# Attention kernel: which engine issues the copies of the negated row maxima into the stacked query rows

A Trainium2 kernel in raw Bass, reviewed for correctness before it was run.

## The reference

~~~python
import numpy as np
import jax
import jax.numpy as jnp
def _softmax(x, axis=-1):
    return jax.nn.softmax(x, axis=axis)
def _gelu(x):
    return jax.nn.gelu(x, approximate=True)
def _silu(x):
    return jax.nn.silu(x)
def _sigmoid(x):
    return jax.nn.sigmoid(x)
def _layernorm(x, axis=-1, eps=1e-05):
    m = jnp.mean(x, axis=axis, keepdims=True)
    v = jnp.var(x, axis=axis, keepdims=True)
    return (x - m) / jnp.sqrt(v + eps)
def _scatter_add(tgt, idx, src, axis=0):
    return tgt.at[idx].add(src)
def _segment_sum(src, seg, n):
    return jax.ops.segment_sum(src, seg, n)
kernel_name = 'mk_seq_postln_d1_jaxref_r4_a786d5'
def setup_inputs(seed: int=0):
    np.random.seed(seed)
    _w = jnp.asarray
    def _L0_attn_setup():
        import jax, jax.numpy as jnp
        import numpy as np
        B, N, E, H = (2, 512, 256, 16)
        D = E // H
        LN_EPS = 1e-05
        key = jax.random.key(seed)
        k1, k2 = jax.random.split(key)
        x = jax.random.normal(k1, (B, N, E), dtype=jnp.float32)
        gamma = jnp.ones((E,), dtype=jnp.float32)
        beta = jnp.zeros((E,), dtype=jnp.float32)
        w_qkv = jax.random.normal(k2, (3 * E, E), dtype=jnp.float32) * E ** (-0.5)
        return {'x': x, 'gamma': gamma, 'beta': beta, 'w_qkv': w_qkv}
    _L0_attn_in = _L0_attn_setup()
    def _L0_ffn_setup():
        import jax, jax.numpy as jnp
        import numpy as np
        D_IN, D_HID = (256, 1024)
        def _ternary(key, shape):
            return jax.random.randint(key, shape, -1, 2).astype(jnp.float32)
        def _tlin(x, w, s):
            return jnp.einsum('bsi,oi->bso', x, w) * s
        key = jax.random.key(seed)
        ks = jax.random.split(key, 12)
        inv = lambda fan: 1.0 / np.sqrt(fan).astype(np.float32)
        return {'x': jax.random.normal(ks[0], (4, 512, D_IN), dtype=jnp.float32), 'w1_w': _ternary(ks[1], (D_HID, D_IN)), 'w1_s': jax.random.uniform(ks[2], (D_HID,), dtype=jnp.float32) * inv(D_IN), 'w2_w': _ternary(ks[3], (D_HID, D_IN)), 'w2_s': jax.random.uniform(ks[4], (D_HID,), dtype=jnp.float32) * inv(D_IN), 'h1_w': _ternary(ks[5], (D_HID, D_HID)), 'h1_s': jax.random.uniform(ks[6], (D_HID,), dtype=jnp.float32) * inv(D_HID), 'h2_w': _ternary(ks[7], (D_HID, D_HID)), 'h2_s': jax.random.uniform(ks[8], (D_HID,), dtype=jnp.float32) * inv(D_HID), 'w3_w': _ternary(ks[9], (D_IN, D_HID)), 'w3_s': jax.random.uniform(ks[10], (D_IN,), dtype=jnp.float32) * inv(D_HID)}
    _L0_ffn_in = _L0_ffn_setup()
    _d = {'L0_attn_x': _L0_attn_in['x'], 'L0_attn_gamma': _L0_attn_in['gamma'], 'L0_attn_beta': _L0_attn_in['beta'], 'L0_attn_w_qkv': _L0_attn_in['w_qkv'], 'L0_ffn_w1_w': _L0_ffn_in['w1_w'], 'L0_ffn_w1_s': _L0_ffn_in['w1_s'], 'L0_ffn_w2_w': _L0_ffn_in['w2_w'], 'L0_ffn_w2_s': _L0_ffn_in['w2_s'], 'L0_ffn_h1_w': _L0_ffn_in['h1_w'], 'L0_ffn_h1_s': _L0_ffn_in['h1_s'], 'L0_ffn_h2_w': _L0_ffn_in['h2_w'], 'L0_ffn_h2_s': _L0_ffn_in['h2_s'], 'L0_ffn_w3_w': _L0_ffn_in['w3_w'], 'L0_ffn_w3_s': _L0_ffn_in['w3_s']}
    _x0 = _d['L0_attn_x']
    _d['L0_attn_x'] = jax.random.normal(jax.random.fold_in(jax.random.key(seed), 1), (1, 4096, 256), dtype=_x0.dtype)
    del _x0
    return _d
def reference(L0_attn_x, L0_attn_gamma, L0_attn_beta, L0_attn_w_qkv, L0_ffn_w1_w, L0_ffn_w1_s, L0_ffn_w2_w, L0_ffn_w2_s, L0_ffn_h1_w, L0_ffn_h1_s, L0_ffn_h2_w, L0_ffn_h2_s, L0_ffn_w3_w, L0_ffn_w3_s):
    def _L0_attn_ref(x, gamma, beta, w_qkv):
        import jax, jax.numpy as jnp
        import numpy as np
        B, N, E, H = (2, 512, 256, 16)
        D = E // H
        LN_EPS = 1e-05
        b, n, e = x.shape
        h, d = (H, E // H)
        mu = jnp.mean(x, axis=-1, keepdims=True)
        var = jnp.mean(jnp.square(x - mu), axis=-1, keepdims=True)
        xn = (x - mu) * jax.lax.rsqrt(var + LN_EPS) * gamma + beta
        qkv = jnp.einsum('bne,fe->bnf', xn, w_qkv)
        q, k, v = jnp.split(qkv, 3, axis=-1)
        def to_heads(t):
            return t.reshape(b, n, h, d).transpose(0, 2, 1, 3)
        q = to_heads(q) * d ** (-0.5)
        k = to_heads(k)
        v = to_heads(v)
        sim = jnp.einsum('bhqd,bhkd->bhqk', q, k)
        causal_mask = jnp.triu(jnp.ones((n, n), dtype=bool), k=1)
        neg = -jnp.finfo(sim.dtype).max
        sim = jnp.where(causal_mask, neg, sim)
        attn = jax.nn.softmax(sim, axis=-1)
        out = jnp.einsum('bhqk,bhkd->bhqd', attn, v)
        return out.transpose(0, 2, 1, 3).reshape(b, n, h * d)
    def _L0_ffn_ref(x, w1_w, w1_s, w2_w, w2_s, h1_w, h1_s, h2_w, h2_s, w3_w, w3_s):
        import jax, jax.numpy as jnp
        import numpy as np
        D_IN, D_HID = (256, 1024)
        def _ternary(key, shape):
            return jax.random.randint(key, shape, -1, 2).astype(jnp.float32)
        def _tlin(x, w, s):
            return jnp.einsum('bsi,oi->bso', x, w) * s
        h = jax.nn.silu(_tlin(x, w1_w, w1_s)) * _tlin(x, w2_w, w2_s)
        h = jax.nn.gelu(_tlin(h, h1_w, h1_s), approximate=False)
        h = jax.nn.gelu(_tlin(h, h2_w, h2_s), approximate=False)
        return _tlin(h, w3_w, w3_s)
    x = L0_attn_x
    x = _layernorm(x + _L0_attn_ref(x, L0_attn_gamma, L0_attn_beta, L0_attn_w_qkv), axis=-1)
    x = _layernorm(x + _L0_ffn_ref(x, L0_ffn_w1_w, L0_ffn_w1_s, L0_ffn_w2_w, L0_ffn_w2_s, L0_ffn_h1_w, L0_ffn_h1_s, L0_ffn_h2_w, L0_ffn_h2_s, L0_ffn_w3_w, L0_ffn_w3_s), axis=-1)
    return x
_drawn_inputs = setup_inputs
def setup_inputs(seed=0):
    import zlib
    import numpy as np
    out = dict(_drawn_inputs(seed))
    spreads = {'L0_attn_gamma': (1.0, 0.2), 'L0_attn_beta': (0.0, 0.1)}
    factors = {'L0_ffn_w1_w': 8.0,
     'L0_ffn_w1_s': 8.0,
     'L0_ffn_w2_w': 8.0,
     'L0_ffn_w2_s': 8.0,
     'L0_ffn_h1_w': 8.0,
     'L0_ffn_h1_s': 8.0,
     'L0_ffn_h2_w': 8.0,
     'L0_ffn_h2_s': 8.0,
     'L0_ffn_w3_w': 8.0,
     'L0_ffn_w3_s': 8.0}
    for name, (base, spread) in spreads.items():
        noise = np.random.default_rng([zlib.crc32(name.encode()), seed]).standard_normal(out[name].shape)
        drawn = base * np.exp(spread * noise) if base else spread * noise
        out[name] = jnp.asarray(drawn.astype(out[name].dtype))
    for name, factor in factors.items():
        out[name] = (out[name] * factor).astype(out[name].dtype)
    return out
~~~

## The kernel before

This version passed the check below.

Parts that the change does not touch are left out, as marked.

~~~python
import concourse.bass as bass
from concourse import mybir
from contextlib import ExitStack
fp32 = mybir.dt.float32
fp32r = mybir.dt.float32r
bf16 = mybir.dt.bfloat16
int32 = mybir.dt.int32
ALU = mybir.AluOpType
ACT = mybir.ActivationFunctionType
AX = mybir.AxisListType
S, E, H, FF = 4096, 256, 16, 1024
D = E // H
P = 128
EC, FC = E // P, FF // P
QB = 512
NJ = S // QB
TI = QB // P
G, GH = 4, 4
GE = GH * D
LOW_BITS = 12
WC = 2048
EPS = 1e-5
MASK = -1e30
VW = 32
ROWS = 4 * D
MROW = P - 2
NST, NMX, NPB = 3, 3, 2
AV_AFTER = 2
NQ = 4
def tiles_of(j):
    return TI * (j + 1)
TBASE = [sum(tiles_of(i) for i in range(j)) for j in range(NJ + 1)]
NT = TBASE[NJ]
# ... lines 34 to 37 left out
NEXT = NJ
def units_of(J):
    return GH * TI * (J % NJ + 1)
class Plan:
    def __init__(self, steps, preps, maxima):
        self.steps, self.preps, self.maxima = steps, preps, maxima
        self.base = {J: sum(units_of(i) for i in maxima if i < J) for J in maxima}
        ahead = [(J, n) for J in maxima for n in range(units_of(J))]
        self.work, at = {}, 0
        for j in steps:
            for t in range(tiles_of(j)):
                self.work[j, t] = ([], [])
        for j in steps:
            T = tiles_of(j)
# ... lines 52 to 54 left out
            for t in range(T):
                upto = begin + (goal - begin) * max(0, min(t + 1, stop) - first) // (stop - first)
                self.work[j, t][0].extend(ahead[at:upto])
                for J, n in ahead[at:upto]:
                    if n == units_of(J) - 1:
                        self.work[j, t][1].append(("max", J))
                if t == ACC_AT and j > 0:
                    self.work[j, t][1].append(("acc", j - 1))
# ... lines 63 to 67 left out
        self.rest = ahead[at:]
        self.misc = [(kind, J) for J in preps if not preps[J] for kind in ("qk", "v")]
        if not steps:
            self.misc += [("max", J) for J in maxima]
        for _, passes in self.work.values():
            self.misc += passes
        if steps:
            self.misc.append(("acc", NJ - 1))
    def prep_count(self, J):
        return 1 + list(self.preps).index(J)
    def max_count(self, J):
        return 1 + self.maxima.index(J)
ACC_AT = 1
LEAD = [20, 10, 8, 8, 8, 8, 0, GH * TI * 3]
STOP = [0, 0, 0, 0, 0, 0, 3, 0]
NEXT_MAX_AT = 11
WITHIN = {J: (J - 3, 2) for J in range(3, NJ)}
START = Plan([], {NEXT: None, NEXT + 1: None, NEXT + 2: None}, [NEXT, NEXT + 1])
GROUP = Plan(range(NJ), {**WITHIN, NEXT: (NJ - 1, 5), NEXT + 1: (NJ - 1, 9), NEXT + 2: (NJ - 1, 13)},
             list(range(2, NEXT + 2)))
LAST = Plan(range(NJ), WITHIN, list(range(2, NJ)))
def block_kernel(nc, x, gamma, beta, wqkv, w1, s1, w2, s2, h1w, h1s, h2w, h2s, w3, s3, out):
    with ExitStack() as ctx:
        def sb(name, shape, dt=fp32):
            return ctx.enter_context(nc.sbuf_tensor(name, shape, dt))
# ... lines 93 to 96 left out
        banks = [ctx.enter_context(nc.psum_tensor(f"bank{i}", [P, 512], fp32)) for i in range(8)]
        with ExitStack() as own:
            def sba(name, shape, dt=fp32):
                return own.enter_context(nc.sbuf_tensor(name, shape, dt))
            xnT = sba("xnT", [P, EC, S])
            KS = sba("KS", [P, GH, S], fp32r)
            QS = sba("QS", [P, NQ, GH, QB], fp32r)
            V = sba("V", [P, S // P, GH, VW])
            qscale = sba("qscale", [P, 1])
            mask = sba("mask", [P, P], bf16)
            ident16 = sba("ident16", [P, P], bf16)
            normalise(nc, x, gamma, beta, xres, ident, eps, xnT, KS, QS, V, qscale, mask, ident16, banks)
            attend(nc, wqkv, xres, ident, xnT, KS, QS, V, qscale, mask, ident16, banks,
                   (w1, w2, h1w, h2w, w3), low_bits)
        inexact = nc.values_load(low_bits[0:1, 0:1], min_val=0, max_val=2 ** LOW_BITS - 1)
# ... lines 112 to 121 left out
def normalise(nc, x, gamma, beta, xres, ident, eps, xnT, KS, QS, V, qscale, mask, ident16, banks):
    with ExitStack() as ctx:
        def sem(name):
            return ctx.enter_context(nc.semaphore(name))
        def sb(name, shape, dt=fp32):
            return ctx.enter_context(nc.sbuf_tensor(name, shape, dt))
# ... lines 128 to 153 left out
        def _(pool):
# ... lines 155 to 167 left out
            pool.memset(V[:, :, :, D:D + 1], 1.0).then_inc(consts, 1)
            pool.wait_ge(consts, 5)
            pool.memset(KS[ROWS:P, :, :].bitcast(fp32), 0.0).then_inc(zeroed, 1)
            pool.wait_ge(zeroed, 5)
            pool.memset(QS[ROWS:P, :, :, :].bitcast(fp32), 0.0).then_inc(zeroed, 1)
            pool.wait_ge(zeroed, 6)
            low = KS[P - 32:P, :, :]
            pool.affine_select(out=low, in_=low.bitcast(fp32), compare_op=ALU.is_gt, fill=1.0, base=MROW - (P - 32),
                               pattern=[[0, GH], [0, S]], channel_multiplier=-1).then_inc(consts, 1)
        @block.scalar
        def _(act):
            act.wait_ge(const_load, 32)
            def deviation(c):
                act.wait_ge(stat_done, 2 * TI * (c + 1))
                act.activation(std[:, :, :], mv[:, :, 1:2], ACT.Sqrt, bias=eps[:, :]).then_inc(std_done, 1)
            act.wait_ge(consts, 1)
            deviation(0)
            for c in range(NJ):
                if c < NJ - 1:
                    deviation(c + 1)
                for f in range(EC):
                    act.wait_ge(xnt_ready, EC * c + f + 1)
                    act.activation(xnT[:, f, QB * c:QB * (c + 1)], banks[(EC * c + f) % 4][:, :], ACT.Identity,
                                   scale=gb[:, 0, f:f + 1], bias=gb[:, 1, f:f + 1]).then_inc(xnt_done, 1)
        @block.vector
        def _(dve):
            for c in range(NJ):
                base = 2 * TI * c
                dve.wait_ge(x_load[c], 16)
                for i in range(TI):
                    dve.bn_stats(stats[:, i, :], xres[:, TI * c + i, :]).then_inc(stat_done, 1)
                dve.wait_ge(stat_done, base + TI)
                for i in range(TI):
                    dve.bn_aggr(mv[:, i, :], stats[:, i, :]).then_inc(stat_done, 1)
                dve.wait_ge(std_done, c + 1)
                dve.reciprocal(rstd[:, :, :], std[:, :, :]).then_inc(rstd_done, 1)
                dve.wait_ge(rstd_done, c + 1)
                if c >= 2:
                    dve.wait_ge(xnt_ready, EC * (c - 1))
                for i in range(TI):
                    dve.tensor_scalar(xn[:, c % 2, i, :], xres[:, TI * c + i, :], mv[:, i, 0:1], rstd[:, i, :],
                                      ALU.subtract, ALU.mult).then_inc(xn_done, 1)
            dve.wait_ge(consts, 2)
            dve.tensor_copy(ident16[:, :], ident[:, :]).then_inc(cast_done, 1)
        @block.tensor
        def _(pe):
            pe.wait_ge(consts, 2)
            for c in range(NJ):
                pe.wait_ge(xn_done, TI * (c + 1))
                for f in range(EC):
                    n = EC * c + f
                    if n >= 4:
                        pe.wait_ge(xnt_done, n - 3)
                    for i in range(TI):
                        last = pe.transpose(banks[n % 4][:, P * i:P * (i + 1)],
                                            xn[:, c % 2, i, P * f:P * (f + 1)], ident[:, :])
                    last.then_inc(xnt_ready, 1)
def attend(nc, wqkv, xres, ident, xnT, KS, QS, V, qscale, mask, ident16, banks, ff_weights, low_bits):
    with ExitStack() as ctx:
        sems = []
        def sem(name):
            sems.append(ctx.enter_context(nc.semaphore(name)))
            return sems[-1]
        def sb(name, shape, dt=fp32):
            return ctx.enter_context(nc.sbuf_tensor(name, shape, dt))
        PR = sb("PR", [P, NPB, GH, QB])
        wg = sb("wg", [P, EC, 3 * GE])
        qk_hi = sb("qk_hi", [P, QB], fp32r)
        qk_lo = sb("qk_lo", [P, QB], fp32r)
        acc_sb = sb("acc_sb", [P, QB])
        pm = sb("pm", [P, GH * TI, NJ])
        rowmax = sb("rowmax", [P, GH * TI])
        mneg = sb("mneg", [P, 2, GH * TI], fp32r)
        mrow = sb("mrow", [2 * GH * TI, P], fp32r)
        recip = sb("recip", [P, TI, GH, 1])
        attn = sb("attn", [P, TI, GH, D])
        low_row = sb("low_row", [1, P])
        low_part = sb("low_part", [P, 1])
        low_max = sb("low_max", [P, 1], int32)
        chunks = [xnT[:, 0, WC * slot:WC * (slot + 1)].bitcast(int32) for slot in range(2)]
        ored = xnT[:, 1, 0:WC].bitcast(int32)
        ST, MX, ACC, MISC = banks[0:NST], banks[NST:NST + NMX], banks[6], banks[7]
        wg_load = sem("wg_load")
        qk_ready = sem("qk_ready")
        hi_done = sem("hi_done")
        lo_done = sem("lo_done")
        stacked = sem("stacked")
        v_ready = sem("v_ready")
        v_done = sem("v_done")
        mx_ready = sem("mx_ready")
        mx_done = sem("mx_done")
        rowmax_done = sem("rowmax_done")
        mneg_hi = sem("mneg_hi")
        mneg_done = sem("mneg_done")
        mt_ready = sem("mt_ready")
        mrow_done = sem("mrow_done")
        max_stacked = sem("max_stacked")
        st_ready = sem("st_ready")
        exp_done = sem("exp_done")
        av_done = sem("av_done")
        acc_done = sem("acc_done")
        at_ready = sem("at_ready")
        recip_done = sem("recip_done")
        attn_done = sem("attn_done")
        res_done = sem("res_done")
        first_chunk = sem("first_chunk")
        chunk_load = [sem(f"chunk_load{i}") for i in range(2)]
        or_done = sem("or_done")
        row_load = sem("row_load")
        def st_count(j, t, h):
            return GH * (TBASE[j] + t) + h + 1
        before_last = GH * TBASE[NJ - 1]
        ST_LAST = [ST[(before_last + s) % NST] for s in range(NST)] + [MX[0]]
        def st_bank(j, t, h):
            n = st_count(j, t, h) - 1
            return ST_LAST[(n - before_last) % len(ST_LAST)] if j == NJ - 1 else ST[n % NST]
        def mx_bank(plan, J, n):
            v = plan.base[J] + n
            return MX[1 + v % (NMX - 1)] if plan.steps and J >= NEXT else MX[v % NMX]
        def tile_count(j, t):
            return TBASE[j] + t + 1
        def weight_chunks():
            for w in ff_weights:
                r = WC // w.shape[1]
                for at in range(0, w.shape[0], P * r):
                    yield w[at:at + P * r, :].rearrange("(p r) f -> p (r f)", r=r).bitcast(int32)
        n_chunks = len(list(weight_chunks()))
        def program(g, plan):
            block = ctx_g.enter_context(nc.Block())
            @block.sync
            def _(sp):
                def load_weights():
                    if NJ - 1 in plan.preps:
                        sp.wait_ge(v_ready, plan.prep_count(NJ - 1))
                    sp.dma_start(wg[:, :, :], wqkv[bass.ds(g + 1, 1), :, :].rearrange("o p (c f) -> p (o c) f", c=EC))\
                      .then_inc(wg_load, 16)
                def stack(j, part, rows_q, rows_k):
                    for r in rows_q:
                        for h in range(GH):
                            sp.dma_start(QS[r * D:(r + 1) * D, j % NQ, h, :].bitcast(fp32),
                                         part[h * D:(h + 1) * D, :].bitcast(fp32)).then_inc(stacked, 16)
                    for r in rows_k:
                        for h in range(GH):
                            sp.dma_start(KS[r * D:(r + 1) * D, h, QB * j:QB * (j + 1)].bitcast(fp32),
                                         part[GE + h * D:GE + (h + 1) * D, :].bitcast(fp32)).then_inc(stacked, 16)
                def stack_block(J):
                    sp.wait_ge(hi_done, plan.prep_count(J))
                    stack(J % NJ, qk_hi, (0, 2), (0, 1))
                    sp.wait_ge(lo_done, plan.prep_count(J))
                    stack(J % NJ, qk_lo, (1, 3), (2, 3))
                def stack_max(J):
                    j = J % NJ
                    sp.wait_ge(mrow_done, plan.max_count(J))
                    for part in range(2):
                        sp.dma_start(QS[MROW + part:MROW + part + 1, j % NQ, :, :].bitcast(fp32),
                                     mrow[part * GH * TI:(part + 1) * GH * TI, :].bitcast(fp32)).then_inc(max_stacked, 16)
                if not plan.steps:
                    load_weights()
                    for J in plan.preps:
                        stack_block(J)
                    for J in plan.maxima:
                        stack_max(J)
                for j in plan.steps:
                    for t in range(tiles_of(j)):
                        if (j, t) == (NJ - 3, 0) and NEXT in plan.preps:
                            load_weights()
                        for kind, J in plan.work[j, t][1]:
                            if kind == "qk":
                                stack_block(J)
                            if kind == "max":
                                stack_max(J)
                if plan is LAST:
                    sp.wait_ge(v_ready, plan.prep_count(NJ - 1))
                    for n, chunk in enumerate(weight_chunks()):
                        if n == 0:
                            sp.dma_start(ored, chunk).then_inc(first_chunk, 16)
                            continue
                        if n >= 3:
                            sp.wait_ge(or_done, n - 2)
                        sp.dma_start(chunks[n % 2], chunk).then_inc(chunk_load[n % 2], 16)
                    sp.wait_ge(or_done, n_chunks + 2)
                    sp.dma_start(low_row[:, :], low_part[:, :]).then_inc(row_load, 16)
                if NEXT in plan.preps:
                    sp.wait_ge(wg_load, 16)
                sp.wait_ge(stacked, 16 * 32 * len(plan.preps))
                sp.wait_ge(max_stacked, 32 * len(plan.maxima))
            @block.scalar
            def _(act):
                def high_part(J):
                    count = plan.prep_count(J)
                    act.wait_ge(qk_ready, count)
                    if count > 1:
                        act.wait_ge(stacked, 16 * 32 * (count - 1))
                    act.activation(qk_hi[:, :], MISC[:, :], ACT.Copy, scale=qscale[:, :]).then_inc(hi_done, 1)
                def copy_v(J):
                    j, count = J % NJ, plan.prep_count(J)
                    act.wait_ge(v_ready, count)
                    act.activation(V[:, TI * j:TI * (j + 1), :, 0:D],
                                   MISC[:, 0:TI * GE].rearrange("p (i h d) -> p i h d", i=TI, h=GH),
                                   ACT.Copy).then_inc(v_done, 1)
                def copy_max(J):
                    count = plan.max_count(J)
                    act.wait_ge(mt_ready, count)
                    if count > 1:
                        act.wait_ge(max_stacked, 32 * (count - 1))
                    act.activation(mrow[:, :], MISC[0:2 * GH * TI, 0:P], ACT.Copy).then_inc(mrow_done, 1)
                def copy_acc(j):
                    act.wait_ge(av_done, tile_count(j, tiles_of(j) - 1))
                    if j >= 1:
                        act.wait_ge(at_ready, j)
                    act.activation(acc_sb[:, :], ACC[:, :], ACT.Copy).then_inc(acc_done, 1)
                if not plan.steps:
                    for J in plan.preps:
                        high_part(J)
                        copy_v(J)
                    for J in plan.maxima:
                        copy_max(J)
                for j in plan.steps:
                    for t in range(tiles_of(j)):
                        off = max(0, P * (t - TI * j))
                        for h in range(GH):
                            act.wait_ge(st_ready, st_count(j, t, h))
                            if h == 0 and tile_count(j, t) > NPB:
                                act.wait_ge(av_done, tile_count(j, t) - NPB)
                            act.activation(PR[:, t % NPB, h, off:QB], st_bank(j, t, h)[:, off:QB], ACT.Exp)\
                               .then_inc(exp_done, 1)
                        if t == 0 and j > 0:
                            copy_acc(j - 1)
                        for kind, J in plan.work[j, t][1]:
                            if kind != "acc":
                                {"qk": high_part, "v": copy_v, "max": copy_max}[kind](J)
                if plan.steps:
                    copy_acc(NJ - 1)
            @block.vector
            def _(dve):
                def split(J):
                    count = plan.prep_count(J)
                    dve.wait_ge(hi_done, count)
                    if count > 1:
                        dve.wait_ge(stacked, 16 * 32 * (count - 1))
                    dve.scalar_tensor_tensor(out=qk_lo[:, :], in0=MISC[:, :], scalar=qscale[:, :],
                                             in1=qk_hi[:, :].bitcast(fp32), op0=ALU.mult, op1=ALU.subtract)\
                       .then_inc(lo_done, 1)
                def maximum(J, n):
                    h, i, c, width = max_unit(J % NJ, n)
                    v = plan.base[J] + n
                    dve.wait_ge(mx_ready, v + 1)
                    dve.reduce_max(pm[:, h * TI + i, c:c + 1], mx_bank(plan, J, n)[:, 0:width], AX.X)\
                       .then_inc(mx_done, 1)
                def row_maximum(J):
                    j, count = J % NJ, plan.max_count(J)
                    dve.wait_ge(mx_done, plan.base[J] + units_of(J))
                    dve.tensor_reduce(rowmax[:, :], pm[:, :, 0:j + 1], axis=AX.X, op=ALU.max).then_inc(rowmax_done, 1)
                    dve.wait_ge(rowmax_done, count)
                    if count > 1:
                        dve.wait_ge(mt_ready, count - 1)
                    dve.tensor_scalar(mneg[:, 0, :], rowmax[:, :], -1.0, None, ALU.mult).then_inc(mneg_hi, 1)
                    dve.wait_ge(mneg_hi, count)
                    dve.scalar_tensor_tensor(out=mneg[:, 1, :], in0=rowmax[:, :], scalar=-1.0,
                                             in1=mneg[:, 0, :].bitcast(fp32), op0=ALU.mult, op1=ALU.subtract)\
                       .then_inc(mneg_done, 1)
                def attention_out(j):
                    dve.wait_ge(at_ready, j + 1)
                    sums = MISC[:, :].rearrange("p (i h w) -> p i h w", i=TI, h=GH)
                    dve.reciprocal(recip[:, :, :, :], sums[:, :, :, D:D + 1]).then_inc(recip_done, 1)
                    dve.wait_ge(recip_done, j + 1)
                    dve.tensor_tensor(attn[:, :, :, :], sums[:, :, :, 0:D],
                                      recip[:, :, :, :].broadcast_to([P, TI, GH, D]), ALU.mult).then_inc(attn_done, 1)
                    dve.wait_ge(attn_done, j + 1)
                    own = xres[:, TI * j:TI * (j + 1), bass.ds(g * GE, GE)]
                    dve.tensor_tensor(own, own, attn[:, :, :, :].rearrange("p i h d -> p i (h d)"), ALU.add)\
                       .then_inc(res_done, 1)
                def test_weights():
                    dve.wait_ge(first_chunk, 16)
                    for n in range(1, n_chunks):
                        dve.wait_ge(chunk_load[n % 2], 16 * ((n + 1) // 2))
                        if n >= 2:
                            dve.wait_ge(or_done, n - 1)
                        dve.tensor_tensor(ored, ored, chunks[n % 2], ALU.bitwise_or).then_inc(or_done, 1)
                    dve.wait_ge(or_done, n_chunks - 1)
                    dve.tensor_scalar(ored, ored, 2 ** LOW_BITS - 1, None, ALU.bitwise_and).then_inc(or_done, 1)
                    dve.wait_ge(or_done, n_chunks)
                    dve.tensor_reduce(low_max[:, :], ored, axis=AX.X, op=ALU.max).then_inc(or_done, 1)
                    dve.wait_ge(or_done, n_chunks + 1)
                    dve.tensor_copy(low_part[:, :], low_max[:, :]).then_inc(or_done, 1)
                    dve.wait_ge(row_load, 16)
                    dve.tensor_reduce(low_bits[:, :], low_row[:, :], axis=AX.X, op=ALU.max).then_inc(or_done, 1)
                    dve.wait_ge(or_done, n_chunks + 3)
                if not plan.steps:
                    for J in plan.preps:
                        split(J)
                    for J, n in plan.rest:
                        maximum(J, n)
                        if n == units_of(J) - 1:
                            row_maximum(J)
                for j in plan.steps:
                    for t in range(tiles_of(j)):
                        units, passes = plan.work[j, t]
                        for J, n in units:
                            maximum(J, n)
                            if n == units_of(J) - 1:
                                row_maximum(J)
                        for kind, J in passes:
                            if kind == "acc":
                                attention_out(J)
                            if kind == "qk":
                                split(J)
                if plan is LAST:
                    test_weights()
                if plan.steps:
                    attention_out(NJ - 1)
            @block.tensor
            def _(pe):
                def misc_free(kind, j):
                    at = plan.misc.index((kind, j))
                    if at == 0:
                        return
                    kind, j = plan.misc[at - 1]
                    if kind == "qk":
                        pe.wait_ge(lo_done, plan.prep_count(j))
                    if kind == "v":
                        pe.wait_ge(v_done, plan.prep_count(j))
                    if kind == "max":
                        pe.wait_ge(mrow_done, plan.max_count(j))
                    if kind == "acc":
                        pe.wait_ge(attn_done, j + 1)
                def project_qk(J):
                    j = J % NJ
                    if J == NEXT:
                        pe.wait_ge(wg_load, 16)
                    misc_free("qk", J)
                    for c in range(EC):
                        last = pe.matmul(MISC[:, :], wg[:, c, 0:2 * GE], xnT[:, c, QB * j:QB * (j + 1)],
                                         start=(c == 0), stop=(c == EC - 1))
                    last.then_inc(qk_ready, 1)
                def project_v(J):
                    j = J % NJ
                    misc_free("v", J)
                    for i in range(TI):
                        at = QB * j + P * i
                        for c in range(EC):
                            last = pe.matmul(MISC[:, GE * i:GE * (i + 1)], xnT[:, c, at:at + P],
                                             wg[:, c, 2 * GE:3 * GE], start=(c == 0), stop=(c == EC - 1))
                    last.then_inc(v_ready, 1)
                def maximum(J, n):
                    j = J % NJ
                    h, i, c, width = max_unit(j, n)
                    v = plan.base[J] + n
                    if n == 0 and J in plan.preps:
                        pe.wait_ge(stacked, 16 * 32 * plan.prep_count(J))
                    if plan.steps and J >= NEXT:
                        pe.wait_ge(mx_done, v if n == 0 and J == NEXT else v - NMX + 2)
                    elif v >= NMX:
                        pe.wait_ge(mx_done, v - NMX + 1)
                    diagonal = c == j
                    bank = mx_bank(plan, J, n)
                    last = pe.matmul(bank[:, 0:width], QS[0:MROW, j % NQ, h, P * i:P * (i + 1)],
                                     KS[0:MROW, h, QB * c:QB * c + width], start=True, stop=not diagonal)
                    if diagonal:
                        last = pe.matmul(bank[:, width - P:width], ident16[:, :], mask[:, :],
                                         start=False, stop=True)
                    last.then_inc(mx_ready, 1)
                def transpose_max(J):
                    misc_free("max", J)
                    pe.wait_ge(mneg_done, plan.max_count(J))
                    pe.transpose(MISC[0:2 * GH * TI, 0:P], mneg[:, :, :].rearrange("p a n -> p (a n)").bitcast(fp32),
                                 ident[:, :]).then_inc(mt_ready, 1)
                def score(j, t, h):
                    off = max(0, P * (t - TI * j))
                    if t == 0 and h == 0 and j in plan.maxima:
                        pe.wait_ge(max_stacked, 32 * plan.max_count(j))
                    count = st_count(j, t, h)
                    if count == before_last + NST + 1:
                        pe.wait_ge(mx_done, plan.base[NJ - 1] + units_of(NJ - 1))
                    elif count > before_last + NST:
                        pe.wait_ge(exp_done, count - NST - 1)
                    elif count > NST:
                        pe.wait_ge(exp_done, count - NST)
                    diagonal = t >= TI * j
                    last = pe.matmul(st_bank(j, t, h)[:, off:QB], KS[:, h, P * t:P * (t + 1)],
                                     QS[:, j % NQ, h, off:QB], start=True, stop=not diagonal)
                    if diagonal:
                        last = pe.matmul(st_bank(j, t, h)[:, off:off + P], mask[:, :], ident16[:, :],
                                         start=False, stop=True)
                    last.then_inc(st_ready, 1)
                def product(j, t):
                    off = max(0, P * (t - TI * j))
                    if t == 0:
                        if j >= 1:
                            pe.wait_ge(acc_done, j)
                        if j in plan.preps:
                            pe.wait_ge(v_done, plan.prep_count(j))
                    pe.wait_ge(exp_done, st_count(j, t, GH - 1))
                    for h in range(GH):
                        last = pe.matmul(ACC[VW * h:VW * (h + 1), off:QB], V[:, t, h, :], PR[:, t % NPB, h, off:QB],
                                         start=(t == 0), stop=(t == tiles_of(j) - 1))
# ... lines 564 to 579 left out
                for j in plan.steps:
                    for t in range(tiles_of(j)):
                        units, passes = plan.work[j, t]
                        for h in range(GH):
                            score(j, t, h)
                            for J, n in units[len(units) * h // GH:len(units) * (h + 1) // GH]:
                                maximum(J, n)
                            if h == AV_AFTER and last_tile:
                                product(*last_tile)
                        last_tile = j, t
                        for kind, J in passes:
                            {"qk": project_qk, "v": project_v, "max": transpose_max, "acc": transpose_acc}[kind](J)
                if plan.steps:
                    product(*last_tile)
# ... lines 594 to 603 left out
def feed_forward_exact(nc, w1, s1, w2, s2, h1w, h1s, h2w, h2s, w3, s3, out, xres, ident, eps, banks):
    with ExitStack() as ctx:
        sems = []
        def sem(name, kept=False):
            s = ctx.enter_context(nc.semaphore("e_" + name))
# ... lines 609 to 611 left out
        def sb(name, shape, dt=fp32):
            return ctx.enter_context(nc.sbuf_tensor("e_" + name, shape, dt))
        NB = 4
        NR, NTMP = 6, 4
        RING, TB = banks[0:NR], banks[6:8]
        UNITS = 3 * FC
        NS = 2 * TI
        NY = 3 * TI
# ... lines 620 to 664 left out
        def program(b):
# ... lines 666 to 812 left out
            def _(pe):
# ... lines 814 to 820 left out
                for T in range(NB):
                    for o in range(FC):
# ... lines 823 to 826 left out
                        for w, at in ((w1_sb, 0), (w2_sb, 1)):
                            for c in range(EC):
                                if o == 0 and at == 0:
                                    pe.wait_ge(x1t_lo, EC * T + c + 1)
                                for part in range(2):
                                    last = pe.matmul(RING[2 * (o % 3) + at][:, :], w[:, c, P * o:P * (o + 1)],
                                                     x1T[:, part, c, :], start=(c == 0 and part == 0),
                                                     stop=(c == EC - 1 and part == 1))
                        last.then_inc(glu_ready, 1)
                    for n in range(2 * FC):
# ... lines 837 to 842 left out
                        for c in range(FC):
                            if o == 0:
                                pe.wait_ge(parts_done, unit(T, FC * layer) + c + 1)
                            for part in range(2):
                                last = pe.matmul(RING[(4 + n) % NR][:, :], w[:, c, P * o:P * (o + 1)],
                                                 hid[:, (T + layer) % 2, part, c, :], start=(c == 0 and part == 0),
                                                 stop=(c == FC - 1 and part == 1))
                        last.then_inc(hid_ready, 1)
                    if T < NB - 1:
                        transpose_x1(T + 1)
                    pe.wait_ge(gelu_done, 2 * FC * T + FC + TI + 2)
                    for c in range(FC):
                        pe.wait_ge(parts_done, unit(T, 2 * FC) + c + 1)
                        for i in range(TI):
                            for part in range(2):
                                last = pe.matmul(RING[2 + i][:, 0:E], hid[:, T % 2, part, c, P * i:P * (i + 1)],
                                                 w3_sb[:, c, :], start=(c == 0 and part == 0),
                                                 stop=(c == FC - 1 and part == 1))
                    last.then_inc(y_ready, 1)
        with ExitStack() as ctx_l:
# ... lines 863 to 880 left out
def feed_forward(nc, w1, s1, w2, s2, h1w, h1s, h2w, h2s, w3, s3, out, xres, ident, eps, banks):
    with ExitStack() as ctx:
        sems = []
        def sem(name, kept=False):
            s = ctx.enter_context(nc.semaphore(name))
# ... lines 886 to 888 left out
        def sb(name, shape, dt=fp32):
            return ctx.enter_context(nc.sbuf_tensor(name, shape, dt))
# ... lines 891 to 911 left out
        NR = 6
        RING, TB = banks[0:NR], banks[6:8]
        NS, NY = 2 * TI, 3 * TI
# ... lines 915 to 934 left out
        def program(b):
# ... lines 936 to 1034 left out
            def _(pe):
# ... lines 1036 to 1043 left out
                for T in range(2):
# ... lines 1045 to 1055 left out
                    for layer in range(2):
                        w = (h1_sb, h2_sb)[layer]
                        for o in range(FC):
# ... lines 1059 to 1061 left out
                            for c in range(FC):
                                if layer == 0 and o == 0:
                                    pe.wait_ge(glu_done, FC * T + max(c, NR - 1) + 1)
                                if layer == 1 and o == 0:
                                    pe.wait_ge(gelu_done, 2 * FC * T + c + 1)
# ... lines 1067 to 1071 left out
                    for i in range(TI):
                        for c in range(FC):
                            if i == 0:
                                pe.wait_ge(gelu_done, 2 * FC * T + FC + max(c, TI + 1) + 1)
                            last = pe.matmul(RING[2 + i][:, 0:E], hid[:, 2, c, P * i:P * (i + 1)], w3_sb[:, c, :],
                                             start=(c == 0), stop=(c == FC - 1))
# ... lines 1078 to 1095 left out
_OUTS = [((1, S, E), "float32")]
def kernel(**inputs):
# ... lines 1098 to 1116 left out
    for name, a in laid.items():
        a = _np.ascontiguousarray(a)
        arrays[f"in_{name}_dram"] = a
        args.append(nc.dram_tensor(f"in_{name}_dram", a.shape, _mybir.dt.from_np(a.dtype), kind="ExternalInput").ap())
    for i, (shape, dtype) in enumerate(_OUTS):
        args.append(nc.dram_tensor(f"out_{i}_dram", shape, _mybir.dt.from_np(_np.dtype(dtype)), kind="ExternalOutput").ap())
# ... lines 1123 to 1126 left out
~~~

## The change

The row maxima, transposed into `mrow`, have to reach rows 126 and 127 of `QS` before the scores of their query block run. The copies used to be queued on the sync engine, behind its stacking transfers and its waits. The change lets ScalarE, which writes `mrow`, wait for its own copy to finish and issue the two DMAs itself. This saves a hop between engines and keeps these small transfers out of the sync queue's order.

~~~diff
--- before.py
+++ after.py
@@ -314,29 +314,19 @@
                     sp.wait_ge(hi_done, plan.prep_count(J))
                     stack(J % NJ, qk_hi, (0, 2), (0, 1))
                     sp.wait_ge(lo_done, plan.prep_count(J))
                     stack(J % NJ, qk_lo, (1, 3), (2, 3))
-                def stack_max(J):
-                    j = J % NJ
-                    sp.wait_ge(mrow_done, plan.max_count(J))
-                    for part in range(2):
-                        sp.dma_start(QS[MROW + part:MROW + part + 1, j % NQ, :, :].bitcast(fp32),
-                                     mrow[part * GH * TI:(part + 1) * GH * TI, :].bitcast(fp32)).then_inc(max_stacked, 16)
                 if not plan.steps:
                     load_weights()
                     for J in plan.preps:
                         stack_block(J)
-                    for J in plan.maxima:
-                        stack_max(J)
                 for j in plan.steps:
                     for t in range(tiles_of(j)):
                         if (j, t) == (NJ - 3, 0) and NEXT in plan.preps:
                             load_weights()
                         for kind, J in plan.work[j, t][1]:
                             if kind == "qk":
                                 stack_block(J)
-                            if kind == "max":
-                                stack_max(J)
                 if plan is LAST:
                     sp.wait_ge(v_ready, plan.prep_count(NJ - 1))
                     for n, chunk in enumerate(weight_chunks()):
                         if n == 0:
@@ -370,8 +360,13 @@
                     act.wait_ge(mt_ready, count)
                     if count > 1:
                         act.wait_ge(max_stacked, 32 * (count - 1))
                     act.activation(mrow[:, :], MISC[0:2 * GH * TI, 0:P], ACT.Copy).then_inc(mrow_done, 1)
+                    act.wait_ge(mrow_done, count)
+                    for part in range(2):
+                        act.dma_start(QS[MROW + part:MROW + part + 1, J % NJ % NQ, :, :].bitcast(fp32),
+                                      mrow[part * GH * TI:(part + 1) * GH * TI, :].bitcast(fp32))\
+                           .then_inc(max_stacked, 16)
                 def copy_acc(j):
                     act.wait_ge(av_done, tile_count(j, tiles_of(j) - 1))
                     if j >= 1:
                         act.wait_ge(at_ready, j)
~~~

## The check

The check is the build for the chip, then a run in the instruction-level simulator with its race detector on. The run must end, and the outputs must be finite and agree with the reference within bounds. The ways it can end:

A. it passes
B. a data race: two accesses to the same memory (SBUF, PSUM or DRAM) that nothing orders, a PSUM bank conflict among them
C. a semaphore race: a wait that different increments can meet, or an increment or clear that is not ordered with a wait and can change what the wait sees
D. deadlock or hang: instructions wait on each other for ever, whether the build finds the cycle, the simulator stops, or the run times out
E. NaN or inf turns up in an output or on the way
F. wrong values: finite, but they differ from the reference by more than the check allows
G. a read of memory that was never written or still holds another tile's data, or an access out of bounds
H. the build refuses the kernel: no space, an operand or instruction that the hardware rules do not allow, or a check of the builder such as low-precision accumulation
I. the chip stops the program with an error

## The review, before the run

The change moves two DMAs per maximum from the sync stream to the end of `copy_max` on ScalarE. The risks are the read of `mrow`, its reuse, the overwrite of `QS` rows 126 and 127, the count on `max_stacked`, and any order that the removed sync waits gave to other transfers.

**`mrow`, write then read.** The activation increments `mrow_done`. The new `act.wait_ge(mrow_done, count)` stands between it and the DMAs, so the DMAs do not rely on queue order. `count` is `plan.max_count(J)`, and one increment comes per maximum, so the value is exact.

**`mrow`, reuse.** The next activation still waits `act.wait_ge(max_stacked, 32 * (count - 1))`. Both DMAs of the previous maximum must have landed, so at most one pair is in flight. A later pair cannot fill an earlier threshold.

**`QS` rows 126 and 127.** `J % NJ % NQ` groups as `(J % NJ) % NQ`, the old slot. The earlier readers of the slot are the scores of the block four before. J = 4..7 are prepared at step J-3, tile 2, so block J-4 has been scored on PE. NEXT and NEXT+1 are prepared in step 7 and use slots 0 and 1, last scored in steps 4 and 5. `transpose_max` follows those matmuls in PE order, and ScalarE waits `mt_ready`. The old path reached the DMAs through the same `mt_ready`.

**Other accesses to `QS`.** `maximum` reads `QS[0:MROW]`, rows 0 to 125. `stack` writes rows 0 to 63. The Pool memset is in an earlier function's block. None meets the DMAs.

**The consumer.** `score` waits `max_stacked` for `32 * plan.max_count(j)` when `j in plan.maxima`. For j = 0 and 1 the copies belong to the preceding program. The sync stream still ends with `sp.wait_ge(max_stacked, 32 * len(plan.maxima))`: 64 in START, 256 in GROUP and 192 in LAST. Each maximum adds 32, so the counts match. All increments are seen before the block ends, which also covers reuse of the semaphores in the next program.

**Order lost on sync.** This deserves the least trust, because sync may now run ahead of maxima it used to wait for.
- `stack_block` still waits `hi_done` and `lo_done`. ScalarE runs `high_part` after any earlier `copy_max` in its stream, and `qk_ready` orders it after the old PE reads of `QS` and `KS`.
- `load_weights` waits `v_ready` for block 7 before it overwrites `wg`. PE is the only reader, and `project_v` is its last read.
- In LAST the weight chunks overwrite `xnT`. The wait on `v_ready` for block 7 follows the last projection that reads `xnT`. Passing that point before the maxima are done exposes nothing, since the maxima do not touch `xnT`.

**Deadlock.** ScalarE's new wait depends only on its own activation, which needs `mt_ready` as before. PE's wait in `score(J, 0, 0)` needs a `copy_max(J)` placed in an earlier tile. The exponentials before it need only scores PE has already issued, plus `av_done` of two tiles back. No cycle appears. In START the order is all preparations and then the maxima on both engines.

**Build and shapes.** The source [16, 128] and destination [1, 4, 512] both hold 2048 elements, with the access patterns that built before. Both sides are bitcast to fp32, so there is no cast. The Trainium skill's page "DMA: Bandwidth & Descriptors" lists ScalarE beside sync as an issuer of hardware-generated DMAs. Partition starts 126 and 16 are unchanged.

**Numerics.** The same bytes go to the same place, so no value changes.

Chances: A 94%, B 2%, C 1%, D 1%, E 0.3%, F 0.7%, G 0.3%, H 0.5%, I 0.2%.

Forecast: A

## The result

The version passed the check.

## An earlier try

An earlier version of this change failed with a semaphore race:

~~~text
SemaphoreRace: Pool (I-7445) drains, which waits for semaphore $123 k_stacked to reach 2816, the software DGE's count for the DMAs it queued on it, but the semaphore is at 2048 after being decremented or cleared without a dma_reset: on hardware Pool is still waiting (dma_reset the semaphore before clearing it).
~~~

From that version to this one:

~~~diff
--- before.py
+++ after.py
@@ -246,19 +246,18 @@
         low_max = sb("low_max", [P, 1], int32)
         chunks = [xnT[:, 0, WC * slot:WC * (slot + 1)].bitcast(int32) for slot in range(2)]
         ored = xnT[:, 1, 0:WC].bitcast(int32)
         ST, MX, ACC, MISC = banks[0:NST], banks[NST:NST + NMX], banks[6], banks[7]
         wg_load = sem("wg_load")
         qk_ready = sem("qk_ready")
         hi_done = sem("hi_done")
         lo_done = sem("lo_done")
         stacked = sem("stacked")
-        k_stacked = sem("k_stacked")
         v_ready = sem("v_ready")
         v_done = sem("v_done")
         mx_ready = sem("mx_ready")
         mx_done = sem("mx_done")
         rowmax_done = sem("rowmax_done")
         mneg_hi = sem("mneg_hi")
         mneg_done = sem("mneg_done")
         mt_ready = sem("mt_ready")
         mrow_done = sem("mrow_done")
@@ -296,70 +295,65 @@
         def program(g, plan):
             block = ctx_g.enter_context(nc.Block())
             @block.sync
             def _(sp):
                 def load_weights():
                     if NJ - 1 in plan.preps:
                         sp.wait_ge(v_ready, plan.prep_count(NJ - 1))
                     sp.dma_start(wg[:, :, :], wqkv[bass.ds(g + 1, 1), :, :].rearrange("o p (c f) -> p (o c) f", c=EC))\
                       .then_inc(wg_load, 16)
-                def stack_q(J):
-                    for done, part, rows in ((hi_done, qk_hi, (0, 2)), (lo_done, qk_lo, (1, 3))):
-                        sp.wait_ge(done, plan.prep_count(J))
-                        for r in rows:
-                            for h in range(GH):
-                                sp.dma_start(QS[r * D:(r + 1) * D, J % NJ % NQ, h, :].bitcast(fp32),
-                                             part[h * D:(h + 1) * D, :].bitcast(fp32)).then_inc(stacked, 16)
+                def stack(j, part, rows_q, rows_k):
+                    for r in rows_q:
+                        for h in range(GH):
+                            sp.dma_start(QS[r * D:(r + 1) * D, j % NQ, h, :].bitcast(fp32),
+                                         part[h * D:(h + 1) * D, :].bitcast(fp32)).then_inc(stacked, 16)
+                    for r in rows_k:
+                        for h in range(GH):
+                            sp.dma_start(KS[r * D:(r + 1) * D, h, QB * j:QB * (j + 1)].bitcast(fp32),
+                                         part[GE + h * D:GE + (h + 1) * D, :].bitcast(fp32)).then_inc(stacked, 16)
+                def stack_block(J):
+                    sp.wait_ge(hi_done, plan.prep_count(J))
+                    stack(J % NJ, qk_hi, (0, 2), (0, 1))
+                    sp.wait_ge(lo_done, plan.prep_count(J))
+                    stack(J % NJ, qk_lo, (1, 3), (2, 3))
                 if not plan.steps:
                     load_weights()
                     for J in plan.preps:
-                        stack_q(J)
+                        stack_block(J)
                 for j in plan.steps:
                     for t in range(tiles_of(j)):
                         if (j, t) == (NJ - 3, 0) and NEXT in plan.preps:
                             load_weights()
                         for kind, J in plan.work[j, t][1]:
                             if kind == "qk":
-                                stack_q(J)
+                                stack_block(J)
                 if plan is LAST:
                     sp.wait_ge(v_ready, plan.prep_count(NJ - 1))
                     for n, chunk in enumerate(weight_chunks()):
                         if n == 0:
                             sp.dma_start(ored, chunk).then_inc(first_chunk, 16)
                             continue
                         if n >= 3:
                             sp.wait_ge(or_done, n - 2)
                         sp.dma_start(chunks[n % 2], chunk).then_inc(chunk_load[n % 2], 16)
                     sp.wait_ge(or_done, n_chunks + 2)
                     sp.dma_start(low_row[:, :], low_part[:, :]).then_inc(row_load, 16)
                 if NEXT in plan.preps:
                     sp.wait_ge(wg_load, 16)
-                sp.wait_ge(stacked, 16 * 16 * len(plan.preps))
-                sp.wait_ge(k_stacked, 16 * 16 * len(plan.preps))
+                sp.wait_ge(stacked, 16 * 32 * len(plan.preps))
                 sp.wait_ge(max_stacked, 32 * len(plan.maxima))
-            @block.gpsimd
-            def _(pool):
-                for J in plan.preps:
-                    j = J % NJ
-                    for done, part, rows in ((hi_done, qk_hi, (0, 1)), (lo_done, qk_lo, (2, 3))):
-                        pool.wait_ge(done, plan.prep_count(J))
-                        for r in rows:
-                            for h in range(GH):
-                                pool.dma_start(KS[r * D:(r + 1) * D, h, QB * j:QB * (j + 1)].bitcast(fp32),
-                                               part[GE + h * D:GE + (h + 1) * D, :].bitcast(fp32)).then_inc(k_stacked, 16)
             @block.scalar
             def _(act):
                 def high_part(J):
                     count = plan.prep_count(J)
                     act.wait_ge(qk_ready, count)
                     if count > 1:
-                        act.wait_ge(stacked, 16 * 16 * (count - 1))
-                        act.wait_ge(k_stacked, 16 * 16 * (count - 1))
+                        act.wait_ge(stacked, 16 * 32 * (count - 1))
                     act.activation(qk_hi[:, :], MISC[:, :], ACT.Copy, scale=qscale[:, :]).then_inc(hi_done, 1)
                 def copy_v(J):
                     j, count = J % NJ, plan.prep_count(J)
                     act.wait_ge(v_ready, count)
                     act.activation(V[:, TI * j:TI * (j + 1), :, 0:D],
                                    MISC[:, 0:TI * GE].rearrange("p (i h d) -> p i h d", i=TI, h=GH),
                                    ACT.Copy).then_inc(v_done, 1)
                 def copy_max(J):
                     count = plan.max_count(J)
@@ -399,20 +393,19 @@
                                 {"qk": high_part, "v": copy_v, "max": copy_max}[kind](J)
                 if plan.steps:
                     copy_acc(NJ - 1)
             @block.vector
             def _(dve):
                 def split(J):
                     count = plan.prep_count(J)
                     dve.wait_ge(hi_done, count)
                     if count > 1:
-                        dve.wait_ge(stacked, 16 * 16 * (count - 1))
-                        dve.wait_ge(k_stacked, 16 * 16 * (count - 1))
+                        dve.wait_ge(stacked, 16 * 32 * (count - 1))
                     dve.scalar_tensor_tensor(out=qk_lo[:, :], in0=MISC[:, :], scalar=qscale[:, :],
                                              in1=qk_hi[:, :].bitcast(fp32), op0=ALU.mult, op1=ALU.subtract)\
                        .then_inc(lo_done, 1)
                 def maximum(J, n):
                     h, i, c, width = max_unit(J % NJ, n)
                     v = plan.base[J] + n
                     dve.wait_ge(mx_ready, v + 1)
                     dve.reduce_max(pm[:, h * TI + i, c:c + 1], mx_bank(plan, J, n)[:, 0:width], AX.X)\
                        .then_inc(mx_done, 1)
@@ -510,20 +503,19 @@
                         for c in range(EC):
                             last = pe.matmul(MISC[:, GE * i:GE * (i + 1)], xnT[:, c, at:at + P],
                                              wg[:, c, 2 * GE:3 * GE], start=(c == 0), stop=(c == EC - 1))
                     last.then_inc(v_ready, 1)
                 def maximum(J, n):
                     j = J % NJ
                     h, i, c, width = max_unit(j, n)
                     v = plan.base[J] + n
                     if n == 0 and J in plan.preps:
-                        pe.wait_ge(stacked, 16 * 16 * plan.prep_count(J))
-                        pe.wait_ge(k_stacked, 16 * 16 * plan.prep_count(J))
+                        pe.wait_ge(stacked, 16 * 32 * plan.prep_count(J))
                     if plan.steps and J >= NEXT:
                         pe.wait_ge(mx_done, v if n == 0 and J == NEXT else v - NMX + 2)
                     elif v >= NMX:
                         pe.wait_ge(mx_done, v - NMX + 1)
                     diagonal = c == j
                     bank = mx_bank(plan, J, n)
                     last = pe.matmul(bank[:, 0:width], QS[0:MROW, j % NQ, h, P * i:P * (i + 1)],
                                      KS[0:MROW, h, QB * c:QB * c + width], start=True, stop=not diagonal)
                     if diagonal:
~~~

## Which parts matter

Each of these was run through the same check:

- the change without its part at lines 318 to 323 (from `def stack_max(J):`) of the kernel before: passed the check
- the change without its part at lines 374 to 374 (from `def copy_acc(j):`) of the kernel before: deadlocked ("DeadlockException: Deadlock detected! / simulate(): machine quiescent with 6 timeline(s) still parked — deadlock: /   core 0 I-519: parked on SemWait { wait: SyncWait { sync_type: semaphore, id: 132, ant_name: Some("max_stacked"), wait_mode: sem_ge_imm, wait_value: Some(32), wait_reg: None }, receive_overhead_ns: 8 }")

## Why

**The transfers have one issuer.** After the change, the only printed instructions that raise `max_stacked` are the two `act.dma_start` calls at the end of `copy_max`. Leaving that part out while `stack_max` stayed removed gave a deadlock, parked on `max_stacked` with `wait_value: Some(32)`.

The code order on ScalarE in START is the first `copy_max`, then the second. The second waits for `mt_ready` and then reaches `act.wait_ge(max_stacked, 32 * (count - 1))`, which is 32 at count 2. The increments it needs should come from the tail of the first `copy_max`. With that tail absent nothing raises the semaphore, so the cause is a missing increment rather than a cycle of waits. The value 32 fits this wait. The tool text alone does not tie I-519 to a trip.

**`mrow` is complete before the DMA reads it.** `act.wait_ge(mrow_done, count)` stands between the activation and the DMAs. The Trainium skill's page "PSUM — Partial Sum Buffer" says a sequencer waits only for earlier engine instructions to be dispatched, not completed. Without this line the DMA could therefore read `mrow` during the write. Not run.

**`mrow` is not overwritten while it is being read.** The wait for `32 * (count - 1)` requires both DMAs of the previous maximum to have landed, so at most one pair is in flight. Two DMAs share the semaphore, but every wait asks for a whole multiple of 32 and no partial value can satisfy it. A threshold of 16 per maximum could have been met before both parts had landed. Not run.

**The slot in `QS` is free.** `maximum` reads `QS[0:MROW]`, rows 0 to 125. Of the two readers printed, only `score`, which reads all rows, reads rows 126 and 127. Block J (4 to 7) is prepared at tile 2 of step J-3, after PE has issued every score of block J-4. ScalarE then waits for `mt_ready`, raised by a later PE instruction. For each `j in plan.steps` that is also in `plan.maxima`, `score` itself waits for `32 * plan.max_count(j)`.

**The counts per program agree.** START has 2 maxima, GROUP 8 and LAST 6, giving 64, 256 and 192. The closing `sp.wait_ge(max_stacked, 32 * len(plan.maxima))` asks for exactly these.

**The choice of queue matters, and the earlier try shows it.** That version already had the ScalarE DMAs, since the printed difference does not touch them. It also issued the `KS` stacking from Pool on `k_stacked`.

START has 3 preparations and GROUP 8, each adding 16 * 16 = 256, so the programs contribute 768 and 2048. Their sum is 2816, the value the Pool drain wanted, while the semaphore stood at 2048. The software DGE's count had run on across programs, and the semaphore had been decremented or cleared without a `dma_reset`.

A final `sp.wait_ge(k_stacked, 16 * 16 * len(plan.preps))` was present and did not help. Returning those transfers to sync and keeping the maxima on ScalarE leaves none of these DMAs on the software path, and the check passes.

**What is not settled.** The other partial run only put back the unused definition of `stack_max`. It passed, which says nothing about ordering. No run dropped a single wait, and none timed the change. The code that clears the semaphores between programs is among the lines left out.

## On a chip

The pass does not show that the DMAs and their semaphores behave the same on silicon when transfers from two hardware queues interleave. The Trainium skill's page "DMA: Bandwidth & Descriptors" says the sync and scalar queues share the same 16 DMA engines and that only the full semaphore count means the data has landed, which the multiples of 32 respect. Nothing shown tells whether the move saves time.

## The review in hindsight

The forecast was right. The deciding steps were the order inside `copy_max` ("The new `act.wait_ge(mrow_done, count)` stands between it and the DMAs") and the three totals 64, 256 and 192 set against the closing wait. The passage on order lost on sync also looked in the right place, because the removed `stack_max` waits had held back later transfers.

One step was weaker than its conclusion. The review wrote: "All increments are seen before the block ends, which also covers reuse of the semaphores in the next program." The earlier try also waited for its full `k_stacked` count at the end of the block, and still failed in the next program. The likely reason that reuse is accepted here is that ScalarE issues hardware-generated DMAs. The review noted that only under build and shapes, and did not connect it to the clearing of the semaphores.

## What to carry to other kernels

When a DMA moves to another engine, count every increment against every wait again, and check that the new issuer waits on its own producer's semaphore before it issues. Remove the old issuer only together with adding the new one: with neither in place, a wait on `max_stacked` parked for ever. If the new issuer is Pool and the semaphore is cleared between programs, a full wait before the clear was not enough in the try above, because the software DGE's count ran on past it; the tool message asks for a `dma_reset` of the semaphore before it is cleared.
